# A change to a kernel

A Trainium2 kernel in raw Bass. Each change is traced through the code before it is run; then its result is given, and at the end why.

## The inputs

From the reference program:

~~~python
kernel_name = 'mk_xattn_ffn_d1_seqx_r8_43a415'
~~~

The reference program's inputs, by name, type and shape:

~~~text
x: float32 [128, 64, 128]
ctx_1024: float32 [128, 64, 128]
L0_xattn_Wq: float32 [128, 128]
L0_xattn_bq: float32 [128]
L0_xattn_Wk: float32 [128, 128]
L0_xattn_bk: float32 [128]
L0_xattn_Wv: float32 [128, 128]
L0_xattn_bv: float32 [128]
L0_xattn_Wo: float32 [128, 128]
L0_xattn_bo: float32 [128]
L0_ffn_Wr: float32 [8, 128]
L0_ffn_br: float32 [8]
L0_ffn_W1: float32 [8, 512, 128]
L0_ffn_b1: float32 [8, 512]
L0_ffn_W2: float32 [8, 128, 512]
L0_ffn_b2: float32 [8, 128]
~~~

## The kernel

This version passes the check below. Parts that the changes do not touch are left out, as marked.

~~~python
import concourse.bass as bass
from concourse import mybir
from contextlib import ExitStack
import numpy as np
P = 128
D = 128
SEQ = 64
BATCH = 128
TOK = BATCH * SEQ
NT = TOK // P
GT = 4
NG = NT // GT
GW = GT * P
H = 16
DK = D // H
HP = H // 2
E = 8
# ... lines 18 to 20 left out
NB = TOK // P + E - 1
PADS = NB - TOK // P
ROWS = E * CAP + PADS * P
ST = 8
NS = NT // ST
RR = 8
ID, MU, RS = D, D + 1, D + 2
RW = D + 4
# ... lines 29 to 36 stand in the diff
    c = np.zeros((P, C_END), np.float32)
    p = np.arange(P)
# ... lines 39 to 48 stand in the diff
    c[:, C_BLK:C_BLK + NB] = np.arange(NB)
    c[:, C_EPS] = EPS
    c[:, C_1H:C_1H + ST] = 1.5
    pad = np.zeros((P, RW), np.float32)
# ... lines 53 to 72 stand in the diff
    def __init__(self, it, r, ring):
        self.it, self.r, self.ring = it, r, ring
        self.n = it * ring + r
    def back(self, k):
        q, r = divmod(self.r - k, self.ring)
        return Step(self.it + q if q else self.it, r, self.ring)
    def turn(self, k):
        return self.it * (self.ring // k) + self.r // k + 1
    def batch(self, m):
        if self.r != m % ST:
# ... lines 83 to 90 stand in the diff
def steps(eng, first, last, ring, body, peel=0, tail=0):
    lo = -(-max(first, peel) // ring)
    hi = (last - tail) // ring
    for n in range(first, lo * ring):
        body(Step(n // ring, n % ring, ring))
    if hi - lo > 1:
        with eng.Fori(lo, hi) as it:
            for r in range(ring):
                body(Step(it, r, ring))
    else:
# ... lines 101 to 106 stand in the diff
    x_v = x.rearrange("(t p) d -> p t d", p=P)
    rows = nc.dram_tensor("rows", (ROWS, RW), f32).ap()
    ctx = ExitStack()
    with ctx:
        def sb(name, *shape, dt=f32):
            return ctx.enter_context(nc.sbuf_tensor(name, list(shape), dt))
        def sem(name):
            return ctx.enter_context(nc.semaphore(name))
        def sems(name, n):
            return [sem(f"{name}{i}") for i in range(n)]
        X = sb("X", P, NT, RW)
        BIG = sb("BIG", P, 3 * TOK)
        QT = BIG[:, 0:TOK]
        KT = BIG[:, TOK:2 * TOK]
        V = BIG[:, 2 * TOK:3 * TOK]
        C = sb("C", P, C_END)
        ident = C[:, C_ID:C_ID + P]
        W = sb("W", P, W_END)
        WQ, WK, WV, WO, BV = (W[:, a:a + D] for a in (W_Q, W_K, W_V, W_O, W_BV))
# ... lines 126 to 148 stand in the diff
        PT = sb("PT", P, 2, HP, P)
        XN = SB[:].rearrange("p r (t d) -> p (r t) d", d=D)[:, 0:2 * GT, :].rearrange("p (r t) d -> p r t d", r=2)
# ... lines 151 to 157 stand in the diff
            v = BIG[:, at:at + n]
            if len(shape) == 2:
                v = v.rearrange("p (a b) -> p a b", a=shape[0])
            if len(shape) == 3:
                v = v.rearrange("p (a b c) -> p a b c", a=shape[0], b=shape[1])
            return v, at + n
        at = 0
        PADR, at = big(at, RW)
        CMP, at = big(at, NB * E)
        TE, at = big(at, 6, E)
        TB, at = big(at, 4, NB)
        TABI, at = big(at, 2, NB)
        TABI = TABI[0:1].bitcast(i32)
        WE, at = big(at, E, WEW)
        RT, at = big(at, RR, RW)
        RN, at = big(at, 4, P)
        XT, at = big(at, 2, P)
        km = KM[:].rearrange("p r h k -> p (r h k)")
        W2 = km[:, 0:E * F].rearrange("p (e c d) -> p e c d", e=E, c=FC)
        WS = km[:, E * F:E * F + 4 * WEW].rearrange("p (r f) -> p r f", r=4)
        HT = SB[:, 0, :].rearrange("p (r f) -> p r f", r=2)
# ... lines 179 to 183 left out
        PS = ctx.enter_context(nc.psum_tensor("PS", [P, 8 * 512], f32))
        def bank(k, n=1):
            return PS[:, 512 * k:512 * (k + n)]
        con_in, w_in, ids_in, w2_in = sem("con_in"), sem("w_in"), sem("ids_in"), sem("w2_in")
        x_in, ct_in = sems("x_in", 4), sems("ct_in", 4)
        stat_done, mv_done, sd_done, rstd_done, xn_done = (sem(n) for n in ("stat_done", "mv_done", "sd_done", "rstd_done", "xn_done"))
        xt_done, xnt_ready = sem("xt_done"), sem("xnt_ready")
        q_done, k_done, v_done = sem("q_done"), sem("k_done"), sem("v_done")
# ... lines 192 to 205 stand in the diff
            sem(n) for n in ("lgp_done", "lg_ready", "top_done", "eq_done", "pref_done", "best_done", "hot_done"))
# ... lines 207 to 221 stand in the diff
            def load_group(s):
                def go(before):
                    if before:
                        sp.wait_ge(stat_done, s.n - 3)
                    sp.dma_start(X[:, bass.ds(s.n * GT, GT), 0:D], x_v[:, bass.ds(s.n * GT, GT), :]).then_inc(x_in[s.r], 16)
                    if isinstance(s.n, int) and s.n == 0:
                        sp.dma_start(C[:], con).then_inc(con_in, 16)
                        sp.dma_start(W[:], wts).then_inc(w_in, 16)
                        sp.dma_start(IDS[:], ids).then_inc(ids_in, 16)
                    if before:
                        sp.wait_ge(v_done, s.n - 3)
                        sp.wait_ge(k_done, s.n - 3)
                    sp.dma_start(CT[:, s.r, :], ctxT[:, bass.ds(s.n * GW, GW)]).then_inc(ct_in[s.r], 16)
                go(not isinstance(s.n, int) or s.n >= 4)
            steps(sp, 0, NG, 4, load_group, peel=4)
            sp.wait_ge(zeroed, 2)
            def spread(s):
                sp.wait_ge(q_kept, s.n + 1)
                sp.sem_inc(spread_go, 1)
# ... lines 241 to 247 stand in the diff
                        sp.dma_start(KM[own, s.r, j, :], KT[own, at]).then_inc(km_in[s.r], 16)
            steps(sp, 0, NG, 2, spread, peel=2)
            sp.wait_ge(s_done, NT)
# ... lines 251 to 257 stand in the diff
            sp.wait_ge(padr_in, 16)
            for k in range(PADS):
                sp.dma_start(rows[E * CAP + k * P:E * CAP + (k + 1) * P, :], PADR[:]).then_inc(pads_out, 16)
            sp.wait_ge(cnt_ready, 1)
            for e in range(E):
                end = sp.value_load(CNTI[0:1, e:e + 1], min_val=0, max_val=ROWS - P)
                sp.dma_start(rows[bass.ds(end, P), :], PADR[:]).then_inc(pads_out, 16)
            sp.wait_ge(tab_ready, 1)
            sp.wait_ge(pads_out, 16 * (PADS + E))
            def load_block(s):
                whole = not isinstance(s.n, int)
# ... lines 269 to 277 left out
        def _(pool):
# ... lines 279 to 293 left out
            def newton(j, first, last):
                for k in range(first, last):
                    turn, part = divmod(k, 4)
# ... lines 297 to 300 left out
                    elif part == 2:
                        op = nc.gpsimd.tensor_tensor(YY[:], C[:, C_1H:C_1H + ST], YY[:], ALU.subtract)
                    else:
                        end = Y[:] if turn < INV_STEPS // 4 - 1 else X[:, bass.ds(j * ST, ST), RS]
                        op = nc.gpsimd.tensor_tensor(end, YY[:], Y[:], ALU.mult)
# ... lines 306 to 319 stand in the diff
                if j is not None:
                    pool.wait_ge(dest_done, j + 1)
                    for q in range(4):
                        need(pool, routed[q], 16 * (ST // 4) * j)
                    pool.sem_inc(sent, 1)
                    nc.gpsimd.tensor_copy(DESTI[:], DEST[:]).then_inc(desti_done, 1)
                    pool.wait_ge(desti_done, j + 1)
                    pool.sem_inc(sent, 1)
# ... lines 328 to 331 left out
                j = s.batch(M_INV[1])
                if j is not None:
                    newton(j, 6, INV_STEPS)
# ... lines 335 to 347 stand in the diff
                nc.gpsimd.indirect_dma_start(
                    out=out, out_offset=bass.IndirectOffsetOnAxis(ap=RT[:, s.r, ID:ID + 1].bitcast(i32), axis=0),
                    in_=YO[:, s.r, :], in_offset=None, bounds_check=last_token, oob_is_err=False).then_inc(y_out[s.r], 16)
            steps(pool, 0, NB, RR, home)
            for r in range(RR):
                pool.wait_ge(y_out[r], 16 * len(range(r, NB, RR)))
        @block.scalar
        def _(act):
            act.wait_ge(con_in, 16)
            def root(n, dst, src, slots, mv, sd, rstd):
                need(act, rstd, n + 1 - slots)
                act.wait_ge(mv, n + 1)
                nc.scalar.activation(dst, src, ACT.Sqrt, bias=C[:, C_EPS:C_EPS + 1]).then_inc(sd, 1)
            def keep(t):
                whole = not isinstance(t.n, int)
# ... lines 363 to 369 left out
                nc.scalar.copy(XNT[:, s.r, :], bank(s.r)).then_inc(xnt_ready, 1)
# ... lines 371 to 373 left out
                nc.scalar.activation(KT[:, bass.ds(s.n * GW, GW)], bank(4 + s.r), ACT.Identity, bias=BQK[:, 1:2]).then_inc(k_kept, 1)
                act.wait_ge(v_done, s.n + 1)
                nc.scalar.copy(V[:, bass.ds(s.n * GW, GW)], bank(6 + s.r)).then_inc(v_kept, 1)
                act.wait_ge(q_done, s.n + 1)
# ... lines 378 to 417 stand in the diff
                whole = not isinstance(s.n, int)
                if whole or 1 <= s.n < NB + 1:
                    b = s.back(1)
                    act.wait_ge(bx_done, b.n + 1)
                    need(act, h_done, b.n - 1)
                    nc.scalar.copy(XT[:, b.r % 2, :], bank(b.r % 2)[:, 0:P]).then_inc(bxt_ready, 1)
                if whole or s.n < NB:
# ... lines 425 to 427 left out
                    nc.scalar.copy(WS[:, s.r % 4, :], WE[:, bass.ds(ex, 1), :].rearrange("p e f -> p (e f)")).then_inc(ws_ready, 1)
                if whole or s.n >= 2:
                    b = s.back(2)
                    act.wait_ge(hb_done, b.n + 1)
                    nc.scalar.activation(HT[:, b.r % 2, :], HT[:, b.r % 2, :], ACT.Relu).then_inc(h_ready, 1)
# ... lines 433 to 439 stand in the diff
                nc.vector.tensor_tensor(ms[:, 1, :], v0, v1, ALU.add)
                nc.vector.tensor_tensor(ms[:, 2, :], m0, m1, ALU.subtract).then_inc(half, 1)
# ... lines 442 to 449 stand in the diff
            def inverse(n, inv, root, sd, rstd, done):
                need(dve, done, n)
                dve.wait_ge(sd, n + 1)
                nc.vector.reciprocal(inv, root).then_inc(rstd, 1)
# ... lines 454 to 456 left out
            def stage1(s):
                whole = not isinstance(s.n, int)
                if whole or s.n < NG:
                    dve.wait_ge(x_in[s.r], 16 * (s.it + 1))
                    xg = X[:, bass.ds(s.n * GT, GT), 0:D]
                    need(dve, half_done, s.n)
                    for t in range(GT):
                        last = nc.vector.bn_stats(STAT[:, t, :], xg[:, t, :])
# ... lines 465 to 471 stand in the diff
                    xb = X[:, bass.ds(b.n * GT, GT), 0:D]
                    inverse(b.n, RSTD[:], SD[:, b.r % 2, :], sd_done, rstd_done, xn_done)
                    for t in range(GT):
                        last = normalise(XN[:, b.r % 2, t, :], xb[:, t, :], MV[:, b.r % 2, 0, t:t + 1], RSTD[:, t:t + 1])
                    last.then_inc(xn_done, 1)
                if not whole and s.n == 1:
# ... lines 478 to 483 stand in the diff
            nc.vector.tensor_copy(BASE[:], C[:, C_BASE:C_BASE + E]).then_inc(base_carry, 1)
            def stage3_early(s):
                j = s.batch(M_TOP)
                if j is not None:
                    need(dve, dest_done, j)
                    need(dve, hot_done, j)
                    dve.wait_ge(lgp_done, 4 * j + 4)
                    dve.wait_ge(inv_step, INV_STEPS * (j + 1))
                    nc.vector.tensor_tensor(PREF[:], bank(7)[:, 2 * P:2 * P + ST * E].rearrange("p (t e) -> p t e", e=E),
                                            X[:, bass.ds(j * ST, ST), RS:RS + 1].to_broadcast([P, ST, E]), ALU.mult).then_inc(scaled, 1)
                    dve.wait_ge(scaled, j + 1)
                    nc.vector.tensor_tensor(LG[:], PREF[:], BR.unsqueeze(1).to_broadcast([P, ST, E]), ALU.add).then_inc(lg_ready, 1)
                    dve.wait_ge(lg_ready, j + 1)
                    nc.vector.tensor_reduce(TOP[:], LG[:], axis=AX.X, op=ALU.max).then_inc(top_done, 1)
                    dve.wait_ge(top_done, j + 1)
                    nc.vector.tensor_tensor(PREF[:], LG[:], TOP[:].unsqueeze(2).to_broadcast([P, ST, E]), ALU.is_ge).then_inc(eq_done, 1)
                j = s.batch(M_HOT)
                if j is not None:
                    dve.wait_ge(eq_done, j + 1)
                    nc.vector.tensor_tensor(LG[:], PREF[:], C[:, C_PREF:C_PREF + E].unsqueeze(1).to_broadcast([P, ST, E]), ALU.mult).then_inc(pref_done, 1)
                    dve.wait_ge(pref_done, j + 1)
                    nc.vector.tensor_reduce(TOP[:], LG[:], axis=AX.X, op=ALU.max).then_inc(best_done, 1)
# ... lines 506 to 510 left out
                if j is not None:
                    dve.wait_ge(rank_done, j + 1)
# ... lines 513 to 515 left out
                    nc.vector.tensor_tensor(POS[:], bank(7)[:, RK:RK + (ST + 1) * E].rearrange("p (t e) -> p t e", e=E),
                                            BASE[:].unsqueeze(1).to_broadcast([P, ST + 1, E]), ALU.add).then_inc(pos_done, 1)
                    dve.wait_ge(pos_done, j + 1)
                    nc.vector.tensor_copy(BASE[:], POS[:, ST, :]).then_inc(base_carry, 1)
                    nc.vector.tensor_tensor(LG[:], POS[:, 0:ST, :], HOT[:, 0:ST, :], ALU.mult).then_inc(posm_done, 1)
                    dve.wait_ge(posm_done, j + 1)
# ... lines 522 to 554 stand in the diff
                    j = s.batch(M_BN + t)
                    if j is not None:
                        if isinstance(s.n, int):
                            dve.wait_ge(x1_done, j * ST + t + 1)
                        x1 = X[:, bass.ds(j * ST + t, 1), 0:D].rearrange("p a d -> p (a d)")
                        nc.vector.bn_stats(STAT2[:, t, :], x1).then_inc(stat2, 1)
# ... lines 561 to 568 stand in the diff
                    nc.vector.tensor_scalar(VAR2[:], VAR2[:], EPS, None, ALU.add).then_inc(seed_step, 1)
                    dve.wait_ge(seed_step, 4 * j + 1)
                    nc.vector.tensor_scalar(YY[:].bitcast(i32), VAR2[:].bitcast(i32), 1, None, ALU.logical_shift_right).then_inc(seed_step, 1)
                    dve.wait_ge(seed_step, 4 * j + 2)
                    nc.vector.tensor_scalar(Y[:].bitcast(i32), YY[:].bitcast(i32), -1.0, float(0x5f3759df), ALU.mult, ALU.add).then_inc(seed_step, 1)
                    dve.wait_ge(seed_step, 4 * j + 3)
# ... lines 575 to 583 stand in the diff
            nc.vector.tensor_copy(CNTI[:], BASE[0:1, :]).then_inc(cnt_ready, 1)
            made = [0]
            def link(ins):
# ... lines 587 to 613 left out
            def ffn(s):
                whole = not isinstance(s.n, int)
# ... lines 616 to 620 left out
                if whole or 2 <= s.n < NB + 2:
# ... lines 622 to 624 left out
                    nc.vector.tensor_tensor(HT[:, b.r % 2, :].rearrange("p (c t) -> p c t", c=FC),
                                            bank(2 + b.r % 2).rearrange("p (c t) -> p c t", c=FC),
                                            WS[:, b.r % 4, F:F + FC].unsqueeze(2).to_broadcast([P, FC, P]),
                                            ALU.add).then_inc(hb_done, 1)
                if whole or s.n >= 3:
# ... lines 630 to 632 left out
                    nc.vector.tensor_tensor(YO[:, b.r, :], bank(4 + b.r % 2)[:, 0:D],
                                            WS[:, b.r % 4, F + FC:WEW], ALU.add).then_inc(yx_done, 1)
                    dve.wait_ge(yx_done, b.n + 1)
                    nc.vector.tensor_tensor(YO[:, b.r, :], YO[:, b.r, :], RT[:, b.r, 0:D], ALU.add).then_inc(yo_ready, 1)
            steps(dve, 0, NB + 3, RR, ffn, peel=RR, tail=3)
        @block.tensor
        def _(pe):
# ... lines 640 to 645 stand in the diff
                nc.tensor.matmul(bank(4 + s.r % 2), WK, CT[:, s.r, :], start=True, stop=True).then_inc(k_done, 1)
                pe.wait_ge(xn_done, s.n + 1)
                need(pe, xnt_ready, s.n - 1)
                for t in range(GT):
                    last = nc.tensor.transpose(bank(s.r % 2)[:, t * P:(t + 1) * P], XN[:, s.r % 2, t, :], ident)
                last.then_inc(xt_done, 1)
# ... lines 652 to 657 stand in the diff
                        last = nc.tensor.matmul(bank(6 + s.r % 2)[h, b * SEQ:(b + 1) * SEQ], CT[:, s.r, b * SEQ:(b + 1) * SEQ],
                                                WV[:, h], start=True, stop=True)
                last.then_inc(v_done, 1)
                pe.wait_ge(xnt_ready, s.n + 1)
                need(pe, q_kept, s.n - 1)
                nc.tensor.matmul(bank(2 + s.r % 2), WQ, XNT[:, s.r % 2, :], start=True, stop=True).then_inc(q_done, 1)
# ... lines 664 to 742 stand in the diff
                    sums = bank(7)[:, RK:RK + (ST + 1) * E]
                    nc.tensor.matmul(sums, COUNT[:, 0, :], HOT[:].rearrange("p t e -> p (t e)"), start=True, stop=False)
                    for t in range(ST):
# ... lines 746 to 755 stand in the diff
                pe.wait_ge(rn_done, s.n + 1)
                need(pe, bxt_ready, s.n - 1)
                nc.tensor.transpose(bank(s.r % 2)[:, 0:P], RN[:, s.r % 4, :], ident).then_inc(bx_done, 1)
            def ffn(s):
                whole = not isinstance(s.n, int)
# ... lines 761 to 764 left out
                if whole or 1 <= s.n < NB + 1:
# ... lines 766 to 769 left out
                    for c in range(FC):
                        last = nc.tensor.matmul(bank(2 + b.r % 2)[:, c * P:(c + 1) * P], WS[:, b.r % 4, c * P:(c + 1) * P],
# ... lines 772 to 777 left out
                if whole or s.n >= 2:
# ... lines 779 to 781 left out
                    for c in range(FC):
                        w = W2[:, bass.ds(ex, 1), c, :].rearrange("p a d -> p (a d)")
                        last = nc.tensor.matmul(bank(4 + b.r % 2)[:, 0:D], HT[:, b.r % 2, c * P:(c + 1) * P], w,
# ... lines 785 to 816 left out
~~~

## The check

Each version is built for the chip and then run in the instruction-level simulator with its race detector on. The run must end, and the outputs must be finite and agree with the reference within bounds. A version can fail by a data race, a semaphore race, a deadlock, NaN or inf, wrong values, a read of memory that it has not written, or a refusal by the build. The simulator fills memory that was never written with NaN and refuses most reads of bytes that still belong to an earlier tile.

## Change 1, to the kernel above

~~~diff
--- before.py
+++ after.py
@@ -29,8 +29,8 @@
 WEW = F + FC + D
 EPS = 1e-5
 SCALE = float(1.0 / np.sqrt(np.float32(DK)))
-C_ID, C_TRI, C_ONE, C_OB, C_PREF, C_BASE, C_LIM, C_BLK, C_EPS, C_1H, C_END = np.cumsum(
-    [0, P, P, P, 2 * 32, E, E, NT, NB, 1, ST]).tolist()
+C_ID, C_TRI, C_ONE, C_OWN, C_DEN, C_SEL, C_PREF, C_BASE, C_LIM, C_BLK, C_EPS, C_1H, C_END = np.cumsum(
+    [0, P, P, P, 2 * DK, GT * 64, GT * P, E, E, NT, NB, 1, ST]).tolist()
 (W_Q, W_K, W_V, W_BQ, W_BK, W_O, W_BV, W_BO, W_R, W_BR, W_END) = np.cumsum(
     [0, D, D, D, 1, 1, D, P, D, E, E]).tolist()
 def constants():
@@ -39,10 +39,14 @@
     c[:, C_ID:C_ID + P] = np.eye(P)
     c[:, C_TRI:C_TRI + P] = p[:, None] < p[None, :]
     c[:, C_ONE:C_ONE + P] = 1
-    for s in range(2):
-        for r in range(2):
-            a = C_OB + 32 * s + 16 * s + DK * r
-            c[SEQ * r:SEQ * r + SEQ, a:a + DK] = 1
+    for r in range(2):
+        half = slice(SEQ * r, SEQ * r + SEQ)
+        c[half, C_OWN + DK * r:C_OWN + DK * (r + 1)] = 1
+        for t in range(GT):
+            for z in range(2):
+                c[half, C_DEN + 64 * t + 32 * z + 16 * z + DK * r + t:C_DEN + 64 * t + 32 * z + 16 * z + DK * (r + 1):GT] = 1
+    for t in range(GT):
+        c[:, C_SEL + P * t:C_SEL + P * (t + 1)] = (p[:, None] // DK == p[None, :] // DK) & (p[:, None] % DK == t)
     c[:, C_PREF:C_PREF + E] = E - np.arange(E)
     c[:, C_BASE:C_BASE + E] = CAP * np.arange(E)
     c[:, C_LIM:C_LIM + NT] = P * np.arange(NT)
@@ -53,20 +57,21 @@
     pad[:, ID] = np.full(P, TOK, np.int32).view(np.float32)
     ids = np.ascontiguousarray(np.arange(TOK, dtype=np.int32).reshape(NT, P).T)
     return c, pad, ids
-M_BN = 4
-M_MOM = 11
-M_INV = (15, 16)
-M_SEED = 12
-M_CEN = 14
-M_TR = 16
-M_LG = 17
-M_TOP = 22
-M_HOT = 23
-M_RANK = 23
-M_POS = 24
+L_RD = 6
+L_MUL = 7
+L_X1 = 8
+M_BN = L_X1 + 1
+M_MOM = M_BN + ST - 1
+M_SEED = 17
+M_INV = (18, 19)
+M_TR = L_X1 + 2
+M_LG = M_TR + 1
+M_TOP = 20
+M_HOT = 21
+M_RANK = 21
+M_POS = 22
+M_OUT = 22
 INV_STEPS = 12
-M_XR = 24
-M_OUT = M_XR + 3
 RK = 2 * P + ST * E
 STEPS = NT - ST + M_OUT + ST // 2
 class Step:
@@ -83,8 +88,6 @@
             return None
         j = self.it - m // ST if m >= ST else self.it
         return None if isinstance(j, int) and not 0 <= j < NS else j
-    def last_batch(self, m):
-        return isinstance(self.it, int) and self.batch(m) == NS - 1
 def need(eng, sem, value):
     if not isinstance(value, int) or value > 0:
         eng.wait_ge(sem, value)
@@ -101,6 +104,9 @@
         hi = lo
     for n in range(hi * ring, last):
         body(Step(n // ring, n % ring, ring))
+def each_step(body):
+    for n in range(STEPS):
+        body(Step(n // ST, n % ST, ST))
 def build(nc, x, ctxT, wts, we, w2, con, pad, ids, out):
     f32, i32 = mybir.dt.float32, mybir.dt.int32
     ALU, ACT, AX = mybir.AluOpType, mybir.ActivationFunctionType, mybir.AxisListType
@@ -126,23 +132,20 @@
         BO = W[:, W_BO:W_BO + D]
         BQK = W[:, W_BQ:W_BQ + 2]
         WR, BR = W[:, W_R:W_R + E], W[:, W_BR:W_BR + E]
-        XC = sb("XC", P, ST, D)
         X1T = sb("X1T", P, 4, 2, P)
         STAT2, MS2 = sb("STAT2", P, ST, 6), sb("MS2", P, 4, ST)
-        MINUS, VAR2 = sb("MINUS", P, ST), sb("VAR2", P, ST)
+        VAR2 = sb("VAR2", P, ST)
         HALF, Y, YY = sb("HALF", P, ST), sb("Y", P, ST), sb("YY", P, ST)
         LG, PREF = sb("LG", P, ST, E), sb("PREF", P, ST, E)
         TOP = sb("TOP", P, ST)
         HOT = sb("HOT", P, ST + 1, E, dt=mybir.dt.bfloat16)
         COUNT = sb("COUNT", P, 2, P, dt=mybir.dt.bfloat16)
-        XR = sb("XR", P, 4, RW)
         BASE = sb("BASE", P, E)
         POS = sb("POS", P, ST + 1, E)
         DEST = sb("DEST", P, ST)
         STAT, MS = sb("STAT", P, GT, 6), sb("MS", P, 4, GT)
         MV = sb("MV", P, 2, 2, GT)
         SD, RSTD = sb("SD", P, 2, GT), sb("RSTD", P, GT)
-        QS = sb("QS", P, 2, GW)
         KM = sb("KM", P, 2, HP, GW)
         SB = sb("SB", P, 2, H * SEQ)
         MX = sb("MX", P, 2, H)
@@ -151,7 +154,8 @@
         XNT = SB[:, 1, :].rearrange("p (r w) -> p r w", r=2)
         CT = PT[:].rearrange("p r (k a) d -> p (r k) (a d)", k=2)
         VP = sb("VP", P, 2, 2, HP, 32)
-        RD = sb("RD", P, P)
+        NUM = sb("NUM", P, 8, P)
+        RD = sb("RD", P, 2, P)
         OT = sb("OT", P, 2, P)
         def big(at, *shape):
             n = int(np.prod(shape))
@@ -192,14 +196,15 @@
         q_kept, k_kept, v_kept = sem("q_kept"), sem("k_kept"), sem("v_kept")
         bo_mm, bo_ready, xb_done = sem("bo_mm"), sem("bo_ready"), sem("xb_done")
         zeroed = sem("zeroed")
-        qs_in, km_in = sems("qs_in", 2), sems("km_in", 2)
+        km_in = sems("km_in", 2)
         vp_done = sem("vp_done")
         s_done, mx_done, sub_done, exp_done = (sem(n) for n in ("s_done", "mx_done", "sub_done", "exp_done"))
         pt_done, pt_ready, od_done, rd_done, ot_ready = (sem(n) for n in ("pt_done", "pt_ready", "od_done", "rd_done", "ot_ready"))
         wo_done, x1_done = sem("wo_done"), sem("x1_done")
-        scores_go, spread_go = sem("scores_go"), sem("spread_go")
+        spread_go = sem("spread_go")
         half_done, gap_done, half2, gap2 = (sem(n) for n in ("half_done", "gap_done", "half2", "gap2"))
-        stat2, mv2, inv_step, xc_done, scaled = (sem(n) for n in ("stat2", "mv2", "inv_step", "xc_done", "scaled"))
+        stat2, mv2, inv_step, scaled = (sem(n) for n in ("stat2", "mv2", "inv_step", "scaled"))
+        num_kept, rdx_done, wr_mm, wr_ready = (sem(n) for n in ("num_kept", "rdx_done", "wr_mm", "wr_ready"))
         seed_step = sem("seed_step")
         id_done, xt2_done, x1t_ready = (sem(n) for n in ("id_done", "xt2_done", "x1t_ready"))
         lgp_done, lg_ready, top_done, eq_done, pref_done, best_done, hot_done = (
@@ -207,15 +212,13 @@
         rank_done, zero_row, pos_done, posm_done, dest_done, desti_done = (
             sem(n) for n in ("rank_done", "zero_row", "pos_done", "posm_done", "dest_done", "desti_done"))
         base_carry = sem("base_carry")
-        routed, sent, xr_ready = sems("routed", 4), sem("sent"), sem("xr_ready")
+        routed, sent = sems("routed", 4), sem("sent")
         padr_in, pads_out = sem("padr_in"), sem("pads_out")
         cnt_ready, tab_step, tab_ready = sem("cnt_ready"), sem("tab_step"), sem("tab_ready")
         rt_in, ws_ready, y_out = sems("rt_in", RR), sem("ws_ready"), sems("y_out", RR)
         we_in, rn_done = sem("we_in"), sem("rn_done")
         bx_done, bxt_ready, h_done, hb_done, h_ready = (sem(n) for n in ("bx_done", "bxt_ready", "h_done", "hb_done", "h_ready"))
         y_done, yx_done, yo_ready = sem("y_done"), sem("yx_done"), sem("yo_ready")
-        def tr_bank(j, i):
-            return i if isinstance(j, int) and j == NS - 1 else 7
         block = ctx.enter_context(nc.Block())
         @block.sync
         def _(sp):
@@ -241,7 +244,6 @@
                 need(sp, s_done, GT * (s.n - 1))
                 sp.sem_inc(spread_go, 1)
                 at = bass.ds(s.n * GW, GW)
-                sp.dma_start(QS[:, s.r, :], QT[:, at]).then_inc(qs_in[s.r], 16)
                 for g in range(2):
                     for j in range(HP):
                         own = slice(SEQ * g + DK * j, SEQ * g + DK * (j + 1))
@@ -251,7 +253,6 @@
             sp.dma_start(W2, w2).then_inc(w2_in, 16)
             sp.wait_ge(vp_done, NT)
             for r in range(2):
-                sp.wait_ge(qs_in[r], 16 * (NG // 2))
                 sp.wait_ge(km_in[r], 16 * H * (NG // 2))
             sp.dma_start(PADR[:], pad).then_inc(padr_in, 16)
             sp.dma_start(WE[:], we).then_inc(we_in, 16)
@@ -306,14 +307,13 @@
                     op.then_inc(inv_step, 1)
                     pool.wait_ge(inv_step, INV_STEPS * j + k + 1)
             def masks(s):
-                whole = not isinstance(s.n, int)
-                if whole or 3 <= s.n < NT + 3:
-                    t = s.back(3)
+                if s.n < NT:
+                    t = s
                     need(pool, od_done, t.n - 1)
                     for z in range(2):
                         dst = VP[:, t.r % 2].rearrange("p b (c z) m -> p (b c) z m", z=2)[:, :, z, 16 * z:16 * z + 16].rearrange("p g (r w) -> p g r w", w=DK)
                         v = V[:, bass.ds(t.n * P, P)].rearrange("p (g z w) -> p g z w", z=2, w=DK)[:, :, z, :].unsqueeze(2).to_broadcast([P, 8, 2, DK])
-                        own = C[:, C_OB:C_OB + 16].rearrange("p (r w) -> p r w", w=DK).unsqueeze(1).to_broadcast([P, 8, 2, DK])
+                        own = C[:, C_OWN:C_OWN + 2 * DK].rearrange("p (r w) -> p r w", w=DK).unsqueeze(1).to_broadcast([P, 8, 2, DK])
                         last = nc.gpsimd.tensor_tensor(dst, v, own, ALU.mult)
                     last.then_inc(vp_done, 1)
                 j = s.batch(M_OUT)
@@ -335,13 +335,12 @@
                 for t in range(ST):
                     j = s.batch(M_OUT + t // 2)
                     if j is not None:
-                        pool.wait_ge(xr_ready, j * ST + t + 1)
                         pool.sem_inc(sent, 1)
                         nc.gpsimd.indirect_dma_start(
                             out=rows, out_offset=bass.IndirectOffsetOnAxis(ap=DESTI[:, t:t + 1], axis=0),
-                            in_=XR[:, t % 4, :], in_offset=None,
+                            in_=X[:, j * ST + t, :], in_offset=None,
                             bounds_check=last_row, oob_is_err=False).then_inc(routed[t % 4], 16)
-            steps(pool, 0, STEPS, ST, masks, peel=32, tail=STEPS - NT)
+            each_step(masks)
             def home(s):
                 pool.wait_ge(yo_ready, s.n + 1)
                 pool.sem_inc(sent, 1)
@@ -378,40 +377,27 @@
                 nc.scalar.activation(QT[:, bass.ds(s.n * GW, GW)], bank(2 + s.r), ACT.Identity, bias=BQK[:, 0:1]).then_inc(q_kept, 1)
             steps(act, 0, NG + 1, 2, keep, peel=4, tail=1)
             def softmax(s):
-                whole = not isinstance(s.n, int)
+                n = s.n
+                if 3 <= n < NT + 3:
+                    act.wait_ge(od_done, n - 2)
+                    need(act, ot_ready, n - 10)
+                    nc.scalar.copy(NUM[:, (n - 3) % 8, :], bank(6)[:, P * ((n - 3) % 2):P * ((n - 3) % 2) + P]).then_inc(num_kept, 1)
+                if 1 <= n < NT + 1:
+                    act.wait_ge(pt_done, 2 * (n - 1) + 1)
+                    nc.scalar.copy(PT[:, (n - 1) % 2, 0:4, :].rearrange("p a b -> p (a b)"), bank(4)).then_inc(pt_ready, 1)
                 for i in range(4):
-                    j = s.batch(M_CEN + i)
-                    if j is not None:
-                        act.wait_ge(mv2, j + 1)
-                        need(act, xt2_done, 4 * j - 3 + i)
-                        for t in (2 * i, 2 * i + 1):
-                            last = nc.scalar.activation(XC[:, t, :], X[:, bass.ds(j * ST + t, 1), 0:D].rearrange("p a d -> p (a d)"),
-                                                        ACT.Identity, bias=MINUS[:, t:t + 1])
-                        last.then_inc(xc_done, 1)
-                for i in range(4):
-                    all_now, alone = s.last_batch(M_TR + 1), s.last_batch(M_TR + 1 + i)
-                    j = NS - 1 if all_now else None if alone else s.batch(M_TR + 1 + i)
+                    j = s.batch(M_TR + 2 * i)
                     if j is not None:
                         act.wait_ge(xt2_done, 4 * j + i + 1)
                         need(act, lgp_done, 4 * j - 3 + i)
-                        nc.scalar.copy(X1T[:, i].rearrange("p t d -> p (t d)"), bank(tr_bank(j, i))[:, 0:2 * P]).then_inc(x1t_ready, 1)
-                for t in range(ST):
-                    j = s.batch(M_XR + t // 2)
-                    if j is not None:
-                        turn = 2 * j + t // 4
-                        need(act, routed[t % 4], 16 * turn)
-                        act.wait_ge(inv_step, INV_STEPS * (j + 1))
-                        nc.scalar.copy(XR[:, t % 4, :], X[:, bass.ds(j * ST + t, 1), :].rearrange("p a w -> p (a w)")).then_inc(xr_ready, 1)
-                if whole or 1 <= s.n < NT + 1:
-                    b = s.back(1)
-                    need(act, od_done, b.n - 1)
-                    for half in range(2):
-                        act.wait_ge(pt_done, 2 * b.n + half + 1)
-                        nc.scalar.copy(PT[:, b.r % 2, 4 * half:4 * half + 4, :].rearrange("p a b -> p (a b)"), bank(4 + half)).then_inc(pt_ready, 1)
-                if whole or s.n < NT:
-                    act.wait_ge(sub_done, s.n + 1)
-                    nc.scalar.activation(SB[:, s.r % 2, :], SB[:, s.r % 2, :], ACT.Exp, scale=SCALE).then_inc(exp_done, 1)
-            steps(act, 0, STEPS, ST, softmax, peel=32, tail=STEPS - NT)
+                        nc.scalar.copy(X1T[:, i].rearrange("p t d -> p (t d)"), bank(6)[:, 2 * P:4 * P]).then_inc(x1t_ready, 1)
+                if 1 <= n < NT + 1:
+                    act.wait_ge(pt_done, 2 * (n - 1) + 2)
+                    nc.scalar.copy(PT[:, (n - 1) % 2, 4:8, :].rearrange("p a b -> p (a b)"), bank(4)).then_inc(pt_ready, 1)
+                if n < NT:
+                    act.wait_ge(sub_done, n + 1)
+                    nc.scalar.activation(SB[:, n % 2, :], SB[:, n % 2, :], ACT.Exp, scale=SCALE).then_inc(exp_done, 1)
+            each_step(softmax)
             act.wait_ge(we_in, 16)
             act.wait_ge(tab_ready, 1)
             def ffn(s):
@@ -433,7 +419,7 @@
             steps(act, 0, NB + 2, RR, ffn, peel=RR, tail=2)
         @block.vector
         def _(dve):
-            def moments(n, st, ms, mean, minus, var, half, gap, mv, var_read):
+            def moments(n, st, ms, mean, var, half, gap, mv, var_read):
                 m0, m1, v0, v1 = (st[:, :, k] for k in (1, 4, 2, 5))
                 need(dve, mv, n)
                 nc.vector.tensor_tensor(ms[:, 0, :], m0, m1, ALU.add)
@@ -442,8 +428,6 @@
                 dve.wait_ge(half, n + 1)
                 need(dve, *var_read)
                 nc.vector.tensor_scalar(mean, ms[:, 0, :], 0.5, None, ALU.mult)
-                if minus is not None:
-                    nc.vector.tensor_scalar(minus, ms[:, 0, :], -0.5, None, ALU.mult)
                 nc.vector.scalar_tensor_tensor(ms[:, 3, :], ms[:, 2, :], 0.25, ms[:, 2, :], ALU.mult, ALU.mult).then_inc(gap, 1)
                 dve.wait_ge(gap, n + 1)
                 nc.vector.scalar_tensor_tensor(var, ms[:, 1, :], 1.0 / D, ms[:, 3, :], ALU.mult, ALU.add).then_inc(mv, 1)
@@ -465,7 +449,7 @@
                     last.then_inc(stat_done, 1)
                     dve.wait_ge(stat_done, s.n + 1)
                     need(dve, xn_done, s.n - 1)
-                    moments(s.n, STAT, MS, MV[:, s.r % 2, 0, :], None, MV[:, s.r % 2, 1, :], half_done, gap_done, mv_done, (sd_done, s.n - 1))
+                    moments(s.n, STAT, MS, MV[:, s.r % 2, 0, :], MV[:, s.r % 2, 1, :], half_done, gap_done, mv_done, (sd_done, s.n - 1))
                 if whole or 1 <= s.n < NG + 1:
                     b = s.back(1)
                     need(dve, xt_done, b.n - 1)
@@ -478,6 +462,8 @@
                     dve.wait_ge(w_in, 16)
                     dve.wait_ge(bo_mm, 1)
                     nc.vector.tensor_tensor(BO, bank(7)[:, 0:D], BO, ALU.add).then_inc(bo_ready, 1)
+                    dve.wait_ge(wr_mm, 1)
+                    nc.vector.scalar_tensor_tensor(WR, bank(7)[:, D:D + E], -1.0 / D, WR, ALU.mult, ALU.add).then_inc(wr_ready, 1)
             steps(dve, 0, NG + 1, 4, stage1, peel=4, tail=1)
             nc.vector.memset(HOT[:, ST, :], 0.0).then_inc(zero_row, 1)
             nc.vector.tensor_copy(COUNT[:].rearrange("p a b -> p (a b)"), C[:, C_TRI:C_TRI + 2 * P]).then_inc(zero_row, 1)
@@ -522,33 +508,31 @@
                     need(dve, desti_done, j)
                     nc.vector.tensor_reduce(DEST[:], LG[:], axis=AX.X, op=ALU.add).then_inc(dest_done, 1)
             def stage2(s):
-                whole = not isinstance(s.n, int)
+                n = s.n
                 stage3_early(s)
-                if whole or s.n < NT:
-                    sc = bank(2 * (s.r % 2), 2).rearrange("p (h k) -> p h k", h=H)
-                    need(dve, sub_done, s.n - 1)
-                    dve.wait_ge(s_done, s.n + 1)
-                    nc.vector.tensor_reduce(MX[:, s.r % 2, :], sc, axis=AX.X, op=ALU.max).then_inc(mx_done, 1)
-                if whole or 3 <= s.n < NT + 3:
-                    b = s.back(3)
-                    dve.wait_ge(wo_done, b.n + 1)
-                    xt = X[:, bass.ds(b.n, 1), 0:D].rearrange("p a d -> p (a d)")
-                    nc.vector.tensor_tensor(xt, bank(6)[:, 0:128], xt, ALU.add).then_inc(x1_done, 1)
-                if whole or s.n < NT:
-                    dve.wait_ge(mx_done, s.n + 1)
-                    need(dve, pt_done, 2 * (s.n - 1))
-                    nc.vector.tensor_tensor(SB[:, s.r % 2].rearrange("p (h k) -> p h k", h=H), sc,
-                                            MX[:, s.r % 2, :].unsqueeze(2).to_broadcast([P, H, SEQ]), ALU.subtract).then_inc(sub_done, 1)
-                if whole or 2 <= s.n < NT + 2:
-                    b = s.back(2)
-                    need(dve, ot_ready, b.n)
-                    if whole:
-                        dve.wait_ge(x1_done, s.n - 3)
-                    dve.wait_ge(od_done, b.n + 1)
-                    nc.vector.reciprocal(RD[:], bank(6)[:, 128:256]).then_inc(rd_done, 1)
-                    dve.wait_ge(rd_done, b.n + 1)
-                    need(dve, wo_done, b.n - 1)
-                    nc.vector.tensor_tensor(OT[:, b.r % 2, :], bank(6)[:, 0:128], RD[:], ALU.mult).then_inc(ot_ready, 1)
+                sc = bank(2 * (n % 2), 2).rearrange("p (h k) -> p h k", h=H)
+                if n < NT:
+                    dve.wait_ge(s_done, n + 1)
+                    nc.vector.tensor_reduce(MX[:, n % 2, :], sc, axis=AX.X, op=ALU.max).then_inc(mx_done, 1)
+                g, late = divmod(n - L_RD, GT)
+                if late == 0 and 0 <= g < NG:
+                    dve.wait_ge(od_done, GT * g + GT)
+                    nc.vector.reciprocal(RD[:, g % 2, :], bank(5)[:, P * (g % 2):P * (g % 2) + P]).then_inc(rd_done, 1)
+                if n < NT:
+                    dve.wait_ge(mx_done, n + 1)
+                    need(dve, pt_done, 2 * (n - 1))
+                    nc.vector.tensor_tensor(SB[:, n % 2].rearrange("p (h k) -> p h k", h=H), sc,
+                                            MX[:, n % 2, :].unsqueeze(2).to_broadcast([P, H, SEQ]), ALU.subtract).then_inc(sub_done, 1)
+                m = n - L_MUL
+                if 0 <= m < NT:
+                    dve.wait_ge(rdx_done, m + 1)
+                    dve.wait_ge(num_kept, m + 1)
+                    need(dve, wo_done, m - 1)
+                    nc.vector.tensor_tensor(OT[:, m % 2, :], bank(7)[:, 0:P], NUM[:, m % 8, :], ALU.mult).then_inc(ot_ready, 1)
+                m = n - L_X1
+                if 0 <= m < NT:
+                    dve.wait_ge(wo_done, m + 1)
+                    nc.vector.tensor_tensor(X[:, m, 0:D], bank(7)[:, P:2 * P], X[:, m, 0:D], ALU.add).then_inc(x1_done, 1)
                 stage3_late(s)
             def stage3_late(s):
                 for t in range(ST):
@@ -561,8 +545,7 @@
                 j = s.batch(M_MOM)
                 if j is not None:
                     dve.wait_ge(stat2, ST * j + ST)
-                    need(dve, xc_done, 4 * j)
-                    moments(j, STAT2, MS2, X[:, bass.ds(j * ST, ST), MU], MINUS[:], VAR2[:], half2, gap2, mv2, (inv_step, INV_STEPS * j))
+                    moments(j, STAT2, MS2, X[:, bass.ds(j * ST, ST), MU], VAR2[:], half2, gap2, mv2, (inv_step, INV_STEPS * j))
                 j = s.batch(M_SEED)
                 if j is not None:
                     dve.wait_ge(mv2, j + 1)
@@ -575,9 +558,8 @@
                     nc.vector.tensor_scalar(HALF[:], VAR2[:], 0.5, None, ALU.mult).then_inc(seed_step, 1)
                     dve.wait_ge(seed_step, 4 * j + 4)
             dve.wait_ge(xb_done, NG)
-            steps(dve, 0, STEPS, ST, stage2, peel=32, tail=STEPS - NT)
+            each_step(stage2)
             for r in range(2):
-                dve.wait_ge(qs_in[r], 16 * (NG // 2))
                 dve.wait_ge(km_in[r], 16 * H * (NG // 2))
             dve.wait_ge(vp_done, NT)
             dve.wait_ge(base_carry, NS + 1)
@@ -640,6 +622,8 @@
             pe.wait_ge(con_in, 16)
             pe.wait_ge(w_in, 16)
             nc.tensor.matmul(bank(7)[:, 0:D], BV, WO, start=True, stop=True).then_inc(bo_mm, 1)
+            pe.wait_ge(bo_ready, 1)
+            nc.tensor.matmul(bank(7)[:, D:D + E], C[:, C_ONE:C_ONE + P], WR, start=True, stop=True).then_inc(wr_mm, 1)
             def stage1(s):
                 pe.wait_ge(ct_in[s.r], 16 * (s.it + 1))
                 need(pe, k_kept, s.n - 1)
@@ -652,6 +636,7 @@
                 need(pe, v_kept, s.n - 1)
                 if isinstance(s.n, int) and s.n == 1:
                     pe.wait_ge(bo_ready, 1)
+                    pe.wait_ge(wr_ready, 1)
                 for b in range(2 * GT):
                     for r in range(2):
                         h = slice(SEQ * r, SEQ * r + SEQ)
@@ -664,79 +649,57 @@
             steps(pe, 0, NG, 4, stage1, peel=4)
             pe.wait_ge(q_kept, NG)
             pe.wait_ge(v_kept, NG)
-            ob = C[:, C_OB:C_OB + 64].rearrange("p (s m) -> p s m", s=2)
-            def feature_major(j, i):
-                pe.wait_ge(xc_done, 4 * j + i + 1)
-                for t in range(2):
-                    last = nc.tensor.transpose(bank(tr_bank(j, i))[:, t * P:(t + 1) * P], XC[:, 2 * i + t, :], ident)
-                last.then_inc(xt2_done, 1)
-            def project(b):
-                pe.wait_ge(ot_ready, b.n + 1)
-                nc.tensor.matmul(bank(6)[:, 0:128], OT[:, b.r % 2, :], WO, start=True, stop=True).then_inc(wo_done, 1)
+            ones = C[:, C_DEN:C_DEN + 64 * GT].rearrange("p (t z m) -> p t z m", t=GT, z=2)
+            def transposes(n, half):
+                for i in range(4):
+                    hp = 4 * half + i
+                    last = nc.tensor.transpose(bank(4)[:, i * P:(i + 1) * P], SB[:, n % 2, hp * P:(hp + 1) * P], ident)
+                last.then_inc(pt_done, 1)
             def stage2(s):
-                whole = not isinstance(s.n, int)
-                if whole or s.n < NT:
-                    slot, t = s.r // GT, s.r % GT
+                n = s.n
+                if n < NT:
+                    grp, t = divmod(n, GT)
                     if t == 0:
-                        pe.wait_ge(qs_in[slot], 16 * (s.it + 1))
-                        pe.wait_ge(km_in[slot], 16 * H * (s.it + 1))
-                    need(pe, sub_done, s.n - 1)
-                    pe.sem_inc(scores_go, 1)
+                        pe.wait_ge(km_in[grp % 2], 16 * H * (grp // 2 + 1))
+                    need(pe, sub_done, n - 1)
                     for g in range(2):
                         for b in range(2):
-                            tok = slice(t * P + SEQ * b, t * P + SEQ * (b + 1))
                             rows_g = slice(SEQ * g, SEQ * (g + 1))
-                            last = nc.tensor.matmul(bank(2 * (s.r % 2) + g)[SEQ * b:SEQ * (b + 1), :], QS[rows_g, slot, tok],
-                                                    KM[rows_g, slot, :, tok], start=True, stop=True)
+                            last = nc.tensor.matmul(bank(2 * (n % 2) + g)[SEQ * b:SEQ * (b + 1), :],
+                                                    QT[rows_g, n * P + SEQ * b:n * P + SEQ * (b + 1)],
+                                                    KM[rows_g, grp % 2, :, t * P + SEQ * b:t * P + SEQ * (b + 1)],
+                                                    start=True, stop=True)
                     last.then_inc(s_done, 1)
-                if whole or 3 <= s.n < NT + 3:
-                    project(s.back(3))
-                if whole or 1 <= s.n < NT + 1:
-                    b1 = s.back(1)
-                    pe.wait_ge(exp_done, b1.n + 1)
-                    need(pe, pt_ready, 2 * b1.n)
-                    for half in range(2):
-                        for hp in range(4 * half, 4 * half + 4):
-                            last = nc.tensor.transpose(bank(4, 2)[:, hp * P:(hp + 1) * P], SB[:, b1.r % 2, hp * P:(hp + 1) * P], ident)
-                        last.then_inc(pt_done, 1)
-                if whole or 2 <= s.n < NT + 2:
-                    b2 = s.back(2)
-                    pe.wait_ge(pt_ready, 2 * b2.n + 2)
-                    pe.wait_ge(vp_done, b2.n + 1)
-                    need(pe, x1_done, b2.n)
-                    for b in range(2):
-                        for z in range(2):
-                            for c in range(4):
-                                nc.tensor.matmul(bank(6)[32 * c:32 * c + 32, SEQ * b:SEQ * b + SEQ],
-                                                 VP[:, b2.r % 2, b, 2 * c + z, :], PT[:, b2.r % 2, 2 * c + z, SEQ * b:SEQ * b + SEQ],
-                                                 start=z == 0, stop=z == 1)
-                    for z in range(2):
-                        for c in range(4):
-                            last = nc.tensor.matmul(bank(6)[32 * c:32 * c + 32, P:2 * P], ob[:, z, :],
-                                                    PT[:, b2.r % 2, 2 * c + z, :], start=z == 0, stop=z == 1)
-                    last.then_inc(od_done, 1)
+                m = n - 1
+                if 0 <= m < NT:
+                    pe.wait_ge(exp_done, m + 1)
+                    need(pe, pt_ready, 2 * m)
+                    transposes(m, 0)
+                need(pe, x1_done, min(n - L_X1, NT))
+                need(pe, ot_ready, min(n - L_MUL, NT))
+                j = s.batch(M_TOP)
+                if j is not None:
+                    pe.wait_ge(scaled, j + 1)
+                j = s.batch(M_POS)
+                if j is not None:
+                    pe.wait_ge(pos_done, j + 1)
+                m = n - L_MUL
+                if 0 <= m < NT:
+                    g, t = divmod(m, GT)
+                    pe.wait_ge(rd_done, g + 1)
+                    nc.tensor.matmul(bank(7)[:, 0:P], C[:, C_SEL + P * t:C_SEL + P * (t + 1)], RD[:, g % 2, :],
+                                     start=True, stop=True).then_inc(rdx_done, 1)
+                m = n - L_X1
+                if 0 <= m < NT:
+                    nc.tensor.matmul(bank(7)[:, P:2 * P], OT[:, m % 2, :], WO, start=True, stop=True).then_inc(wo_done, 1)
                 for i in range(4):
-                    j = s.batch(M_LG + i)
+                    j = s.batch(M_LG + 2 * i)
                     if j is not None:
                         pe.wait_ge(x1t_ready, 4 * j + i + 1)
-                        if i == 0:
-                            need(pe, pos_done, j)
                         for t in range(2):
                             at = 2 * P + (2 * i + t) * E
                             last = nc.tensor.matmul(bank(7)[:, at:at + E], X1T[:, i, t, :], WR, start=True, stop=True)
                         last.then_inc(lgp_done, 1)
-                for i in range(4):
-                    j = s.batch(M_TR + i)
-                    if j is None or s.last_batch(M_TR + i):
-                        continue
-                    need(pe, x1t_ready, 4 * j + i)
-                    if i == 0:
-                        need(pe, pos_done, j)
-                    feature_major(j, i)
-                if s.last_batch(M_TR):
-                    pe.wait_ge(sub_done, NT)
-                    for i in range(4):
-                        feature_major(NS - 1, i)
                 j = s.batch(M_RANK)
                 if j is not None:
                     pe.wait_ge(hot_done, j + 1)
@@ -746,10 +709,46 @@
                         last = nc.tensor.matmul(sums[:, (t + 1) * E:].rearrange("p (t e) -> p t e", e=E), COUNT[:, 1, :],
                                                 HOT[:, t:t + 1, :].to_broadcast([P, ST - t, E]), start=False, stop=t == ST - 1)
                     last.then_inc(rank_done, 1)
+                turned = 0
+                for i in range(4):
+                    j = s.batch(M_TR + 2 * i)
+                    if j is not None:
+                        need(pe, num_kept, min(n - 2, NT))
+                        for t in range(2):
+                            last = nc.tensor.transpose(bank(6)[:, (2 + t) * P:(3 + t) * P], X[:, j * ST + 2 * i + t, 0:D], ident)
+                        last.then_inc(xt2_done, 1)
+                        turned = 4 * j + i + 1
+                m = n - 1
+                if 0 <= m < NT:
+                    pe.wait_ge(pt_ready, 2 * m + 1)
+                    transposes(m, 1)
+                m = n - 2
+                if 0 <= m < NT:
+                    pe.wait_ge(pt_ready, 2 * m + 2)
+                    pe.wait_ge(vp_done, m + 1)
+                    need(pe, num_kept, m)
+                    need(pe, x1t_ready, turned)
+                    for b in range(2):
+                        for z in range(2):
+                            for c in range(4):
+                                at = P * (m % 2) + SEQ * b
+                                nc.tensor.matmul(bank(6)[32 * c:32 * c + 32, at:at + SEQ],
+                                                 VP[:, m % 2, b, 2 * c + z, :], PT[:, m % 2, 2 * c + z, SEQ * b:SEQ * b + SEQ],
+                                                 start=z == 0, stop=z == 1)
+                    g, t = divmod(m, GT)
+                    if t == 0:
+                        need(pe, rd_done, g)
+                    at = P * (g % 2)
+                    for z in range(2):
+                        for c in range(4):
+                            last = nc.tensor.matmul(bank(5)[32 * c:32 * c + 32, at:at + P], ones[:, t, z, :],
+                                                    PT[:, m % 2, 2 * c + z, :], start=t == 0 and z == 0, stop=t == GT - 1 and z == 1)
+                    last.then_inc(od_done, 1)
             pe.wait_ge(zero_row, 2)
-            steps(pe, 0, STEPS, ST, stage2, peel=24, tail=STEPS - NT)
+            each_step(stage2)
             pe.wait_ge(sub_done, NT)
             pe.wait_ge(pt_ready, 2 * NT)
+            pe.wait_ge(rd_done, NG)
             pe.wait_ge(w2_in, 16)
             pe.wait_ge(tab_ready, 1)
             def transpose_rows(s):
~~~

### Trace

1. The diff in order.
- Constants: `C_OB` goes; `C_OWN`, `C_DEN` (4×64 columns) and `C_SEL` (4×128) come. The `M_*` offsets change, `L_RD, L_MUL, L_X1 = 6, 7, 8`, and `each_step` unrolls all steps.
- SBUF: XC, MINUS, XR and QS leave; NUM (8 slots) comes and RD gets two slots.
- Semaphores: qs_in, scores_go, xc_done and xr_ready leave; num_kept, rdx_done, wr_mm and wr_ready come.
- SP: the QS copy and its waits go.
- Pool: masks run at step n, and the scatter reads `X` directly.
- ACT: copies bank 6 to NUM, bank 4 to PT by halves, and bank 6 columns 256:512 to X1T.
- DVE: WR is centred; reciprocal from bank 5; OT and X1 from bank 7.
- PE: scores read QT; bank 4 holds transposes, bank 5 denominators, bank 6 numerators and X1 transposes, bank 7 the RD spread, WO, logits and ranks.

2. Space and step count. Per partition about 10336 bytes leave (XC 4096, QS 4096, XR 2112, MINUS 32) and about 7488 come (NUM 4096, RD 512, constants 720×4), so the total falls. NT is 64 and STEPS is 64−8+22+4 = 82. The last scatter is j=7, t=7 at 56+22+3 = 81, which is inside the loop.

3. Do the packed denominators leave a zero for the reciprocal? For tile t, `C_DEN` sets columns 16z+8r+t and +4. Over t=0..3 every row of a head gets a positive sum. `C_SEL` for t picks row 8·(p//8)+t, tile t's denominator. Closed.

4. Does accumulation in bank 5 survive four steps? Start is set at `t == 0 and z == 0`, once per quadrant c. The Trainium skill's PSUM page says a first matmul clears bits, not data, over its bank and quadrants. Group g+1 in the other 128 columns starts only after group g is complete. At t==0, `need(pe, rd_done, g)`: for m=4 at step 6 this asks for rd_done 1. DVE step 6 takes the reciprocal on `od_done` 4, produced by PE step 5. Neither collision nor cycle occurs here.

5. Bank 4: the second half waits `pt_ready, 2 * m + 1` and the next first half waits `2 * m`, so PE and ACT alternate. PT slot n−1 reuses n−3, and ACT has waited `od_done, n - 2`. Closed.

6. Bank 6: X1 transposes wait `num_kept, min(n - 2, NT)`, which covers the copy of m=n−3. Numerators then wait `x1t_ready, turned` and `num_kept, m`. At n=10, turned = 1; the i values fall at residues 2, 4, 6, 0, one per step. Reads and writes alternate. NUM slot reuse: `ot_ready, n - 10` covers m=n−11, the slot's old user.

7. X rows. The transpose of tiles 8j+2i and 8j+2i+1 is at n=8j+10+2i, and `x1_done` n−8 = 8j+2i+2 covers both. bn_stats waits `x1_done, j * ST + t + 1`. The scatter follows `dest_done`, which follows top, `scaled`, `inv_step` and hence MU and RS. Uncentred logits are balanced by WR minus its column mean (ones·WR, −1/D), stored before wr_ready, which PE awaits at stage 1, s.n==1. WR is legal as a DVE operand, with one PSUM input.

8. QT is read directly after `q_kept, NG`; SP overwrites it only after `s_done, NT`. OT reuse is covered by `wo_done, m - 1`. RD slot g is rewritten at step 4g+6, when earlier multiplies have already seen rdx_done for group g−2.

9. Deadlock. PE step n needs x1_done n−8 and ot_ready n−7, which DVE step n−1 supplies from wo and rdx of PE step n−1. `scaled` at step 20 needs lgp of step 17 and Newton of 18 and 19. `pos_done` at 22 needs the rank of 21, whose hot comes early in DVE step 21. ACT's waits follow PE's order. No cycle appears.

10. Bank 7. Before its block PE waits x1_done, ot_ready, scaled and pos_done, which closes every older DVE read. Within the block it issues, with no DVE wait between:
`nc.tensor.matmul(bank(7)[:, 0:P], ... RD[:, g % 2, :], ...).then_inc(rdx_done, 1)`
`nc.tensor.matmul(bank(7)[:, P:2 * P], OT[:, m % 2, :], WO, ...).then_inc(wo_done, 1)`.
Does DVE read bank 7 while the second writes it? DVE waits `rdx_done, m + 1`, `num_kept, m + 1` and `wo_done, m - 1`, then reads `bank(7)[:, 0:P]`. At n=8 m is 1: rdx_done 2, num_kept 2, and wo_done 0 is no wait at all. PE's WO matmul of tile 0 goes into the same bank, all quadrants, unordered with that read. At n=30, m=23: wo_done 22 means tiles 0 to 21, while the matmul of step 30 is tile 22, counted 23. The wait falls one short of covering the co-issued write.

11. Does other work separate them? For n<64 DVE does a 1024-wide max and subtract before the multiply, which often delays it past WO, though no wait says so. From n=64 on, `if n < NT` removes both. At n=65 DVE comes almost straight to `rdx_done, 59` for m=58, and PE issues WO of tile 57 right behind the matmul that releases it. Steps 65 to 70 repeat the unordered pair, though at 66 and 68 to 70 DVE has some work before the multiply, so the overlap is likely at some of them as well as unordered.

12. Neighbours: the X1 read waits `wo_done, m + 1` only, while logits at 8j+11, 13, 15, 17 follow WO in the same bank with nothing holding them for that read. The columns are disjoint (0:128, 128:256, 256:320). The Trainium skill's PSUM page nevertheless says that a TensorE write and a VectorE access to one bank and quadrant collide even at disjoint columns, and asks for guarding by bank and quadrant.

13. Weighing. Space, accumulation, values and waiting cycles close. The fault standing is the unordered PE write of WO against the DVE read of the spread reciprocal in bank 7, most exposed in the drain steps. The remaining doubt is whether the detector counts disjoint columns of a bank. The forecast is a race by PSUM bank conflict.

Verdict before the run: it fails with a data race (chance of passing: 40 in 100).

### Result

The version failed with a data race.

~~~text
PsumBankConflict: PSUM bank conflict (core 0): DVE READ(PS) and the earlier PE WRITE(PS) both use PSUM bank 7, partitions 0-31, and nothing orders them: the earlier instruction is PE instruction #597 and engine DVE is only synchronized with PE instructions through #596.
Prior Instruction I-5667 :  PE Matmult out=[dt.float32@PS_set+3712:[[4096, 128], [1, 128]]] in=[dt.float32@W_set+386:[[786, 128], [1, 128]], dt.float32@OT_set:[[256, 128], [1, 128]]] start_tensor_calc=True stop_tensor_calc=True tile_size=(128, 128) tile_position=(0, 0)  update:S[wo_done]++1
Current Instruction I-3580 : DVE TensorTensor wait:S[num_kept]>=2 out=[dt.float32@OT_set+128:[[256, 128], [1, 128]]] in=[dt.float32@PS_set+3584:[[4096, 128], [1, 128]], dt.float32@NUM_set+128:[[1024, 128], [1, 128]]] op=AluOpType.mult  update:S[ot_ready]++1
~~~

## Trying a fix

Step 10 names this pair: I-5667 writes PS+3712 for WO tile 0, I-3580 reads PS+3584 for m=1, short of `wo_done` 1. Step 12's logits, and the ranks too, stay unordered against bank 7 reads, so WO must come last and be awaited.

~~~diff
--- before.py
+++ after.py
@@ -66,5 +66,5 @@
 M_INV = (18, 19)
 M_TR = L_X1 + 2
-M_LG = M_TR + 1
+M_LG = M_TR + 2
 M_TOP = 20
 M_HOT = 21
@@ -528,5 +528,5 @@
                     dve.wait_ge(rdx_done, m + 1)
                     dve.wait_ge(num_kept, m + 1)
-                    need(dve, wo_done, m - 1)
+                    need(dve, wo_done, m)
                     nc.vector.tensor_tensor(OT[:, m % 2, :], bank(7)[:, 0:P], NUM[:, m % 8, :], ALU.mult).then_inc(ot_ready, 1)
                 m = n - L_X1
@@ -684,4 +684,21 @@
                 if j is not None:
                     pe.wait_ge(pos_done, j + 1)
+                for i in range(4):
+                    j = s.batch(M_LG + 2 * i)
+                    if j is not None:
+                        pe.wait_ge(x1t_ready, 4 * j + i + 1)
+                        for t in range(2):
+                            at = 2 * P + (2 * i + t) * E
+                            last = nc.tensor.matmul(bank(7)[:, at:at + E], X1T[:, i, t, :], WR, start=True, stop=True)
+                        last.then_inc(lgp_done, 1)
+                j = s.batch(M_RANK)
+                if j is not None:
+                    pe.wait_ge(hot_done, j + 1)
+                    sums = bank(7)[:, RK:RK + (ST + 1) * E]
+                    nc.tensor.matmul(sums, COUNT[:, 0, :], HOT[:].rearrange("p t e -> p (t e)"), start=True, stop=False)
+                    for t in range(ST):
+                        last = nc.tensor.matmul(sums[:, (t + 1) * E:].rearrange("p (t e) -> p t e", e=E), COUNT[:, 1, :],
+                                                HOT[:, t:t + 1, :].to_broadcast([P, ST - t, E]), start=False, stop=t == ST - 1)
+                    last.then_inc(rank_done, 1)
                 m = n - L_MUL
                 if 0 <= m < NT:
@@ -693,21 +710,4 @@
                 if 0 <= m < NT:
                     nc.tensor.matmul(bank(7)[:, P:2 * P], OT[:, m % 2, :], WO, start=True, stop=True).then_inc(wo_done, 1)
-                for i in range(4):
-                    j = s.batch(M_LG + 2 * i)
-                    if j is not None:
-                        pe.wait_ge(x1t_ready, 4 * j + i + 1)
-                        for t in range(2):
-                            at = 2 * P + (2 * i + t) * E
-                            last = nc.tensor.matmul(bank(7)[:, at:at + E], X1T[:, i, t, :], WR, start=True, stop=True)
-                        last.then_inc(lgp_done, 1)
-                j = s.batch(M_RANK)
-                if j is not None:
-                    pe.wait_ge(hot_done, j + 1)
-                    sums = bank(7)[:, RK:RK + (ST + 1) * E]
-                    nc.tensor.matmul(sums, COUNT[:, 0, :], HOT[:].rearrange("p t e -> p (t e)"), start=True, stop=False)
-                    for t in range(ST):
-                        last = nc.tensor.matmul(sums[:, (t + 1) * E:].rearrange("p (t e) -> p t e", e=E), COUNT[:, 1, :],
-                                                HOT[:, t:t + 1, :].to_broadcast([P, ST - t, E]), start=False, stop=t == ST - 1)
-                    last.then_inc(rank_done, 1)
                 turned = 0
                 for i in range(4):
~~~

Logits and ranks now precede the spread and WO, so `wo_done` m covers the step's bank 7 writes. A hidden value fault goes too: batch j+1's first logits at 8j+19 overwrote batch j's before the read at 8j+20; `M_LG` 12 puts them behind `scaled`. Ranks wait only for DVE's early part, so no cycle appears. Left-out lines and later scatter steps remain the doubt. Chance of passing: 77 in 100.

The patched version passed the check.

The run confirms that the patched order passes, values included; it was not run on a chip. The patch cures the fault. It gives up overlap: the spread and WO now stand behind logits and ranks, and the multiply behind WO. "WO must come last" is too strong: by the code, DVE waits on `lgp_done` and `rank_done` beside `wo_done` m would also order these accesses. "Ranks wait only for DVE's early part" rests on left-out lines. The `M_LG` hunk was not run alone.

## Why change 1 failed

The rule is from the Trainium skill's PSUM page: a TensorE write and a VectorE read are to be ordered by bank and quadrant, even at disjoint columns. Each matmul that may write the reader's bank and quadrant therefore has to be covered by the reader's wait or held until the read is done; a wait only for the matmul that makes the data does not cover a later one. Before the change WO wrote bank 6, ahead of the numerators in PE order, and the multiply's `od_done` wait covered both. Bank 7 took no DVE read for each tile.

The second fault's rule is that a batch's columns are read before the next batch writes them. Before the change the logits began at 8j+17 and were read at 8j+22, and the next batch's began at 8j+25. The change made the read 8j+20 and the next write 8j+19.

By that page a chip would be harmed whenever the two bank accesses overlap: `PSUM_COLLISION` and wrong data read. How often they would overlap is not run.

The trace in hindsight. Step 10 decided it, and its counts for n=8 hold.

Step 12's pair, logits against the X1 read, is real by the code; the step leaves out the ranks, which were as loose. In the patched version both precede WO in PE order, so the DVE waits on `wo_done` cover them. Step 13's doubt about disjoint columns is settled: the checker counts them.

One fault was missed. Batch j+1's first logits went at step 8j+19 into columns that DVE reads for batch j at step 8j+20, and PE waits `scaled` for j only at 8j+20. By the code this makes step 13's statement that values close false. What it would have given was not run. The patched version starts them at 8j+20, behind that wait.

Step 10 rests on printed lines. Step 9 also rests on left-out lines, for the increment of `hot_done` and the first part of Newton.

To carry over. When several matmuls issued back to back share one PSUM bank and quadrant, check that the reader's wait covers the last of them, not only the one that makes its data, or that the later ones wait for the read. When step offsets shift, check that a batch's columns are read before the next batch's first write.
